# A change to a kernel

A Trainium2 kernel in raw Bass. Each change is traced through the code before it is run; then its result is given, and at the end why.

## The inputs

From the reference program:

~~~python
kernel_name = 'mk_sandwich_d2_jaxref_r8_f2eb36'
~~~

The reference program's inputs, by name, type and shape:

~~~text
L0_attn_hidden: float32 [8, 512, 128]
L0_attn_Wk: float32 [32, 128]
L0_attn_Wv: float32 [32, 128]
L0_attn_Wq: float32 [32, 128]
L0_attn_Wo: float32 [128, 32]
L0_attn_ckw: float32 [32, 4]
L0_attn_ckb: float32 [32]
L0_attn_cvw: float32 [32, 4]
L0_attn_cvb: float32 [32]
L0_attn_cqw: float32 [32, 4]
L0_attn_cqb: float32 [32]
L0_attn_mW1: float32 [32, 32]
L0_attn_mW2: float32 [32, 32]
L0_attn_aW: float32 [32, 128]
L0_attn_ab: float32 [32]
L0_attn_eW: float32 [32, 128]
L0_attn_eb: float32 [32]
L0_attn_tW: float32 [32, 128]
L0_attn_tb: float32 [32]
L0_attn_norm_g: float32 [128]
L0_attn_gW: float32 [128, 128]
L0_attn_gb: float32 [128]
L0_ffn_gate_w: float32 [8, 128]
L0_ffn_beta: float32 [8]
L0_ffn_gate_proj_w: float32 [8, 128, 256]
L0_ffn_up_proj_w: float32 [8, 128, 256]
L0_ffn_down_proj_w: float32 [8, 256, 128]
L0_ffn_shared_gate_w: float32 [1, 128, 256]
L0_ffn_shared_up_w: float32 [1, 128, 256]
L0_ffn_shared_down_w: float32 [1, 256, 128]
L1_attn_gamma: float32 [128]
L1_attn_beta: float32 [128]
L1_attn_W_in: float32 [256, 128]
L1_attn_conv_w: float32 [128, 1, 3]
L1_attn_W_x: float32 [32, 128]
L1_attn_W_dt: float32 [128, 128]
L1_attn_b_dt: float32 [128]
L1_attn_A_log: float32 [128, 16]
L1_attn_D_param: float32 [128]
L1_attn_W_out: float32 [128, 128]
L1_ffn_ln_gamma: float32 [128]
L1_ffn_ln_beta: float32 [128]
L1_ffn_router_w: float32 [8, 128]
L1_ffn_gate_up_w: float32 [8, 512, 128]
L1_ffn_down_w: float32 [8, 128, 256]
~~~

## The kernel

This version passes the check below. Parts that the changes do not touch are left out, as marked.

~~~python
from contextlib import ExitStack, contextmanager
import numpy as np
import concourse.bass as bass
from concourse import mybir
F32 = mybir.dt.float32
BF16 = mybir.dt.bfloat16
I32 = mybir.dt.int32
ALU = mybir.AluOpType
ACT = mybir.ActivationFunctionType
AX = mybir.AxisListType.X
P = 128
BATCH, SEQ, H = 8, 512, 128
# ... lines 13 to 15 left out
GROUPS, B4 = 2, 4
D = 32
CHUNK = 64
CHUNKS = SEQ // CHUNK
# ... lines 20 to 26 left out
PARTS = [
    ("proj", 6 * D), ("gate", H), ("gate_b", H), ("norm_g", H), ("wo", B4 * H),
    ("conv_w", 12), ("conv_b", 3), ("bias3", 3), ("mem", 2 * D),
# ... lines 30 to 32 left out
    ("ident", P), ("quad", P), ("neg_i", CHUNK), ("mean_bd", P), ("mean_sel", B4 * 64),
# ... lines 34 to 36 left out
AT = {}
# ... lines 38 to 42 left out
class Count:
    def __init__(self):
        self.base, self.k = 0, 0
    def one(self):
        self.k += 1
        return 1
    @property
    def now(self):
        return self.base + self.k
    @contextmanager
    def loop(self, eng, n, per):
        start = self.now
        with eng.Fori(0, n) as i:
            self.base, self.k = start + i * per, 0
# ... lines 57 to 63 stand in the diff
    with ctx:
        def sb(name, shape, dt=F32):
            return ctx.enter_context(nc.sbuf_tensor(name, shape, dt))
        def sem(name):
            return ctx.enter_context(nc.semaphore(name))
        xres = sb("xres", [P, TILES, H])
        pk = sb("pk", [P, PACKED])
        def par(name, a=0, b=None):
            at, width = AT[name]
            return pk[:, at + a:at + (width if b is None else b)]
# ... lines 74 to 78 left out
        def carve(name, shape, dt=F32):
            n = int(np.prod(shape[1:])) // (2 if dt == BF16 else 1)
            a = scratch[:, carved[0]:carved[0] + n]
            carved[0] += n
            assert carved[0] <= SCRATCH, (name, carved[0])
            if dt != F32:
                a = a.bitcast(dt)
            axes = " ".join(f"a{k}" for k in range(1, len(shape)))
            if len(shape) == 2:
                return a
            return a.rearrange(f"p ({axes}) -> p {axes}", **{f"a{k}": shape[k] for k in range(1, len(shape))})
        ident, quad = par("ident"), par("quad")
# ... lines 91 to 99 left out
        bank = ctx.enter_context(nc.psum_tensor("bank", [P, 8, 512], F32))
        S = {}
        def sg(name):
            if name not in S:
                S[name] = sem(name)
# ... lines 105 to 110 stand in the diff
            s = st[:, lo:hi, :]
            nc.vector.tensor_tensor(lnt[:, 0, 0:n], s[:, :, 1], s[:, :, 4], ALU.add).then_inc(v_step, cv.one())
            nc.vector.tensor_tensor(lnt[:, 1, 0:n], s[:, :, 1], s[:, :, 4], ALU.subtract).then_inc(v_step, cv.one())
            nc.vector.tensor_tensor(lnt[:, 2, 0:n], s[:, :, 2], s[:, :, 5], ALU.add).then_inc(v_step, cv.one())
            v.wait_ge(v_step, cv.now)
# ... lines 116 to 119 left out
            v.wait_ge(v_step, cv.now)
            if twice:
                nc.vector.tensor_tensor(var[:, lo:hi], lnt[:, 1, 0:n], lnt[:, 2, 0:n], ALU.add).then_inc(v_step, cv.one())
                v.wait_ge(v_step, cv.now)
# ... lines 124 to 163 left out
        def prep_gpsimd(pool):
            nc.gpsimd.memset(zeros[:, :], 0.0).then_inc(sg("zeros_ready"), 1)
            nc.gpsimd.memset(pow_c[:, :], -0.5).then_inc(p_step, cp.one())
            pool.wait_ge(p_step, cp.now)
            rsqrts(0, 16)
            rsqrts(16, 32)
        def prep_vector(v):
            v.sem_inc(sg("gt_free"), 1)
            v.sem_inc(sg("pre_free"), 1)
# ... lines 173 to 176 left out
            for g in range(GROUPS):
# ... lines 178 to 180 left out
                v.wait_ge(v_step, cv.now)
                moments(v, g * 16, g * 16 + 16)
            v.wait_ge(sg("rstd_ready"), 2)
            with cv.loop(v, GROUPS, 9) as g:
                def gate_add(b4):
                    v.wait_ge(sg("gt_done"), g * B4 + b4 + 1)
                    nc.vector.tensor_tensor(
                        gate_t[:, bass.ds(g * 16 + b4 * TPB, TPB), :],
                        bank[:, GB, :].rearrange("p (j c) -> p j c", j=TPB),
                        gb_n[:, None, :].broadcast_to([P, TPB, H]), ALU.add).then_inc(sg("gt_free"), 1)
                for b4 in range(B4):
                    v.wait_ge(sg("xn_free"), g * B4 + b4 + 1)
                    for j in range(TPB):
                        t = g * 16 + b4 * TPB + j
                        i = nc.vector.tensor_scalar(xn[:, b4 % 2, j, :], xres[:, t, :], mean[:, bass.ds(t, 1)],
                                                    rstd[:, bass.ds(t, 1)], ALU.subtract, ALU.mult)
                    i.then_inc(sg("xn_ready"), 1)
                    if b4 >= 1:
                        gate_add(b4 - 1)
                gate_add(B4 - 1)
                v.wait_ge(sg("pre_ready"), g + 1)
                for tap in range(4):
                    for kind in range(3):
                        src = pre[:, kind, tap:tap + SEQ]
                        dst = kvq[:, kind, g, :]
                        w = par("conv_w", kind * 4 + tap, kind * 4 + tap + 1)
                        if tap == 0:
                            i = nc.vector.tensor_scalar(dst, src, w, par("conv_b", kind, kind + 1), ALU.mult, ALU.add)
                        else:
                            i = nc.vector.scalar_tensor_tensor(dst, src, w, dst, ALU.mult, ALU.add)
                        if tap < 3:
                            i.then_inc(v_step, cv.one())
                    if tap < 3:
                        v.wait_ge(v_step, cv.now)
# ... lines 215 to 219 left out
            starts = lambda a: a.rearrange("p (c t) -> p c t", t=CHUNK)[:, :, 0:1]
# ... lines 221 to 228 left out
            v.wait_ge(v_step, cv.now)
            nc.vector.tensor_copy(starts(tmp(2)), starts(tmp(0))).then_inc(v_step, cv.one())
            nc.vector.tensor_copy(starts(tmp(3)), starts(tmp(1))).then_inc(v_step, cv.one())
            v.wait_ge(v_step, cv.now)
            nc.vector.memset(starts(tmp(0)), 0.0).then_inc(v_step, cv.one())
            nc.vector.memset(starts(tmp(1)), 0.0).then_inc(v_step, cv.one())
            v.wait_ge(v_step, cv.now)
            nc.vector.tensor_tensor_scan(flat(e_st), tmp(0), tmp(2), 0.0, ALU.mult, ALU.add).then_inc(v_step, cv.one())
            nc.vector.tensor_tensor_scan(flat(w_st), tmp(1), tmp(3), 0.0, ALU.mult, ALU.add).then_inc(v_step, cv.one())
            v.wait_ge(v_step, cv.now)
            nc.vector.tensor_tensor_scan(flat(b_st), tmp(1), flat(e_st), 0.0, ALU.mult, ALU.add).then_inc(v_step, cv.one())
            v.wait_ge(v_step, cv.now)
# ... lines 241 to 244 left out
            v.wait_ge(v_step, cv.now)
            v.sem_inc(sg("bank_free"), 1)
# ... lines 247 to 249 left out
            nc.vector.scalar_tensor_tensor(
                yco.rearrange("p (c t) -> p c t", t=CHUNK),
                bank[:, 4:8, :].rearrange("p b n -> p (b n)").rearrange("p (c t) -> p c t", t=CHUNK), 0.1,
                par("neg_i")[:, None, :].broadcast_to([P, 4 * CHUNKS, CHUNK]),
                ALU.mult, ALU.mult).then_inc(v_step, cv.one())
            v.wait_ge(v_step, cv.now)
            nc.vector.tensor_tensor_scan(xco, eta_c, yco, 0.0, ALU.mult, ALU.add).then_inc(v_step, cv.one())
            v.wait_ge(v_step, cv.now)
            nc.vector.tensor_tensor_scan(yco, keep_c, xco, 0.0, ALU.mult, ALU.add).then_inc(sg("coef_ready"), 1)
        def prep_tensor(pe):
            pe.sem_inc(sg("xn_free"), 2)
            pe.sem_inc(sg("xT_free"), 2)
            pe.wait_ge(sg("packed_in"), 16)
            pe.wait_ge(sg("gw_ready"), 1)
            with pe.Fori(0, GROUPS) as g:
                for b4 in range(B4):
                    u = g * B4 + b4
                    pe.wait_ge(sg("xn_ready"), u + 1)
                    for j in range(TPB):
                        i = nc.tensor.transpose(bank[:, TB, j * P:(j + 1) * P], xn[:, b4 % 2, j, :], ident)
# ... lines 270 to 272 left out
                    for j in range(TPB):
                        i = nc.tensor.matmul(bank[:, GB, j * H:(j + 1) * H], xT[:, b4 % 2, j * P:(j + 1) * P],
                                             gw_n[:, :], start=True, stop=True)
                    i.then_inc(sg("gt_done"), 1)
                    if b4 == 0:
                        pe.wait_ge(sg("kinds_free"), g + 1)
                    for kind in range(6):
                        i = nc.tensor.matmul(bank[D * b4:D * b4 + D, 2 + kind, :], par("proj", kind * D, kind * D + D),
                                             xT[:, b4 % 2, :], start=True, stop=True)
# ... lines 282 to 284 left out
            for k, s in enumerate((sge, sga)):
# ... lines 286 to 288 left out
            def spread(s, at):
                for b4 in range(B4):
                    for g in range(GROUPS):
                        i = nc.tensor.matmul(bank[64 * g:64 * g + 64, at + b4, :], par("mean_sel", b4 * 64, b4 * 64 + 64),
# ... lines 293 to 300 left out
        def prep_scalar(act):
            act.sem_inc(sg("kinds_free"), 1)
# ... lines 303 to 305 left out
            for n in range(2):
                for h in range(HALVES):
                    act.dma_start(rows_d[n][h].rearrange("(s p) c -> p s c", p=P),
                                  zeros[:, None, :].broadcast_to([P, HALF_SLOTS, H])).then_inc(sg("zeroed"), 16)
            act.wait_ge(sg("packed_in"), 16)
            act.wait_ge(sg("pre_zero"), 1)
            with act.Fori(0, GROUPS) as g:
                for b4 in range(B4):
                    u = g * B4 + b4
                    act.wait_ge(sg("xn_free"), u + 3)
                    act.wait_ge(sg("xT_free"), u + 1)
                    nc.scalar.activation(xT[:, b4 % 2, :], bank[:, TB, :], ACT.Identity).then_inc(sg("xT_ready"), 1)
                act.wait_ge(sg("xT_free"), g * B4 + B4 + 2)
                act.wait_ge(sg("pre_free"), g + 1)
                for kind in range(3):
                    i = nc.scalar.activation(pre[:, kind, 3:3 + SEQ], bank[:, 2 + kind, :], ACT.Identity)
                i.then_inc(sg("pre_ready"), 1)
                nc.scalar.activation(sga[:, g, :], bank[:, 5, :], ACT.Sigmoid, bias=par("bias3", 0, 1))
                nc.scalar.activation(sge[:, g, :], bank[:, 6, :], ACT.Sigmoid, bias=par("bias3", 1, 2))
                nc.scalar.activation(tabs[:, g, :], bank[:, 7, :], ACT.Abs, bias=par("bias3", 2, 3))
                nc.scalar.activation(tlin[:, g, :], bank[:, 7, :], ACT.Identity,
# ... lines 327 to 329 left out
            act.wait_ge(a_step, ca.now)
            nc.scalar.activation(tabs[:, :, :], tabs[:, :, :], ACT.Ln, bias=1.0).then_inc(sg("theta_parts"), 1)
        ks = carve("ks", [P, 2, GROUPS, CHUNK])
        vs = carve("vs", [P, 2, GROUPS, CHUNK])
        qx = carve("qx", [P, 2, GROUPS, B4, CHUNK])
        qa = carve("qa", [P, 2, GROUPS, CHUNK])
        qb = carve("qb", [P, 2, GROUPS, CHUNK])
        kh = carve("kh", [P, 2, P])
        vt = carve("vt", [P, P])
# ... lines 339 to 345 stand in the diff
        sig = carve("sig", [P, P])
        dsilu = carve("dsilu", [P, P])
        hT = carve("hT", [P, 2, GROUPS, CHUNK])
        eT = carve("eT", [P, GROUPS, CHUNK])
        p1 = carve("p1", [P, B4, CHUNK])
        p2 = carve("p2", [P, B4, CHUNK])
        sig2 = carve("sig2", [P, GROUPS, CHUNK])
        h2 = carve("h2", [P, GROUPS, CHUNK])
        h2x = carve("h2x", [P, GROUPS, B4, CHUNK])
        h2a = carve("h2a", [P, GROUPS, CHUNK])
        h2b = carve("h2b", [P, GROUPS, CHUNK])
        wc = carve("wc", [P, GROUPS, 2, D])
        sc = carve("sc", [P, GROUPS, 2, D])
        sd = carve("sd", [P, GROUPS, 2, D])
        wx = carve("wx", [P, 2, GROUPS * 2, B4, D])
# ... lines 361 to 370 stand in the diff
            return bass.ds(i * CHUNK, CHUNK)
        def expand(dst, src):
            return nc.vector.tensor_tensor(
                dst, src[:, :, :, :].rearrange("p g k d -> p (g k) d")[:, :, None, :].broadcast_to([P, 4, B4, D]),
                quad4[:, None, :, :].broadcast_to([P, 4, B4, D]), ALU.mult)
        def chunks_on(eng, step):
            step(0, 0, True, False)
            with eng.Fori(0, (CHUNKS - 2) // 2) as r:
                step(2 * r + 1, 1, True, True)
                step(2 * r + 2, 0, True, True)
            step(CHUNKS - 1, 1, True, True)
            step(CHUNKS, 0, False, True)
        def recur_gpsimd(pool):
            pool.wait_ge(sg("coef_ready"), 1)
            def stage(i, p):
                nc.gpsimd.tensor_copy(ks[:, p], kvq[:, 0, :, at(i)])
                nc.gpsimd.tensor_copy(vs[:, p], kvq[:, 1, :, at(i)])
                for g in range(GROUPS):
                    nc.gpsimd.tensor_tensor(qx[:, p, g], kvq[:, 2, g, at(i)][:, None, :].broadcast_to([P, B4, CHUNK]),
                                            quad_t.broadcast_to([P, B4, CHUNK]), ALU.mult)
                nc.gpsimd.tensor_tensor(qa[:, p], kvq[:, 2, :, at(i)], w_st[:, :, at(i)], ALU.mult)
                nc.gpsimd.tensor_tensor(qb[:, p], kvq[:, 2, :, at(i)], b_st[:, :, at(i)],
                                        ALU.mult).then_inc(sg("staged"), 1)
            def step(i, p, chain, back):
                if back:
                    pool.wait_ge(sg("h2_ready"), i)
                    nc.gpsimd.tensor_tensor(h2a[:, :, :], h2[:, :, :], w_st[:, :, at(i - 1)], ALU.mult)
                    nc.gpsimd.tensor_tensor(h2b[:, :, :], h2[:, :, :], b_st[:, :, at(i - 1)],
                                            ALU.mult).then_inc(sg("h2ab"), 1)
# ... lines 400 to 411 stand in the diff
                    if back:
                        pool.wait_ge(sg("r1_done"), i)
                    stage(i + 1, 1 - p)
                step(i, p, chain, back)
# ... lines 416 to 421 stand in the diff
                    nc.scalar.activation(sig[:, :], bank[:, A_B, 0:P], ACT.Sigmoid).then_inc(sg("sig_ready"), 1)
# ... lines 423 to 449 stand in the diff
                nc.vector.tensor_copy(wc[:, g], par("mem").rearrange("p (k d) -> p k d", k=2)).then_inc(v_step, cv.one())
            nc.vector.memset(sc[:, :, :, :], 0.0).then_inc(v_step, cv.one())
            v.wait_ge(v_step, cv.now)
# ... lines 453 to 524 stand in the diff
                expand(wx[:, 1 - p], wc).then_inc(sg("wx_ready"), 1)
                for g in range(GROUPS):
                    nc.vector.scalar_tensor_tensor(sc[:, g], sc[:, g], last(e_st, g), fresh(g, 0),
                                                   ALU.mult, ALU.add).then_inc(v_step, cv.one())
                v.wait_ge(v_step, cv.now)
# ... lines 530 to 544 stand in the diff
                step(2 * r + 2, 0, True, True)
            step(CHUNKS - 1, 1, True, True)
            step(CHUNKS, 0, False, True)
# ... lines 548 to 572 stand in the diff
                    pe.wait_ge(sg("wx_ready"), i + 1)
                    for g in range(GROUPS):
                        j = nc.tensor.matmul(bank[64 * g:64 * g + 64, A_B, 0:P], ks[:, p, g, :], w(p, g, 0),
                                             start=True, stop=True)
                    j.then_inc(sg("a_done"), 1)
                    for k, src in enumerate((ks, vs)):
# ... lines 579 to 626 stand in the diff
                            for b4 in range(B4):
                                j = nc.tensor.matmul(
                                    bank[D * b4:D * b4 + D, G_B + g, 64 * k:64 * k + 64],
# ... lines 630 to 635 stand in the diff
            for n in range(GROUPS * TPB):
                g, j = divmod(n, TPB)
                if n >= 2:
                    pe.wait_ge(sg("o_read"), n - 1)
                nc.tensor.matmul(bank[:, n % 2, :], ret[:, g, j * P:(j + 1) * P], par("wo"),
                                 start=True, stop=True).then_inc(sg("o_done"), 1)
        tiles = lambda a: a[:, :].rearrange("p (t c) -> p t c", t=TILES)
        o_all = tiles(big[2])
        carved[0] = 0
        o_sq = kvq[:, :, :, :].rearrange("p k g n -> p (k g) n")
        def post_scalar(act):
            o5 = o_all.rearrange("p (g b j) c -> p g b j c", g=GROUPS, b=B4)
            for n in range(GROUPS * TPB):
                g, j = divmod(n, TPB)
                act.wait_ge(sg("o_done"), n + 1)
                src = bank[:, n % 2, :].rearrange("p (b c) -> p b c", b=B4)
                nc.scalar.activation(o5[:, g, :, j, :], src, ACT.Identity)
# ... lines 653 to 655 left out
        def post_vector(v):
            s4 = st[:, :, 0].rearrange("p (g b j) -> p g b j", g=GROUPS, b=B4)
            for n in range(GROUPS * TPB):
                g, j = divmod(n, TPB)
                v.wait_ge(sg("o_read"), n + 1)
                nc.vector.tensor_reduce(s4[:, g, :, j], o_sq[:, n % 2, :].rearrange("p (b c) -> p b c", b=B4),
                                        AX, ALU.add).then_inc(sg("sq_read"), 1)
# ... lines 663 to 665 left out
            v.wait_ge(sg("rstd_ready"), n_asked[0])
            def gated(b):
                for t in range(b * TPB, (b + 1) * TPB):
                    i = nc.vector.scalar_tensor_tensor(o_all[:, t, :], o_all[:, t, :], rstd[:, t:t + 1],
                                                       gate_t[:, t, :], ALU.mult, ALU.mult)
# ... lines 671 to 679 stand in the diff
            vdo(v, i)
        def flow_vector(v, src, finish, twice, follow, lag):
            branch, fresh = {}, {}
            for s in range(BATCH + 2 + lag):
# ... lines 684 to 686 left out
                if 0 <= s - 1 < BATCH:
# ... lines 688 to 690 left out
                    for t in range(b * TPB, (b + 1) * TPB):
                        i = nc.vector.tensor_scalar(src[:, t, :], src[:, t, :], mean[:, t:t + 1], rstd[:, t:t + 1],
                                                    ALU.subtract, ALU.mult)
                    vdo(v, i)
                    vdo(v, nc.vector.tensor_tensor(xres[:, four, :], xres[:, four, :], src[:, four, :], ALU.add))
# ... lines 696 to 756 left out
        def route_scalar(act, n, half):
            for b in range(BATCH):
# ... lines 759 to 761 left out
                nc.scalar.activation(turned(n, b), bank[:, T0 + b % 2, :], ACT.Identity).then_inc(sg("xb_ready"), 1)
# ... lines 763 to 765 left out
        def route_tensor(pe, n):
            pe.wait_ge(sg("o_read"), GROUPS * TPB)
            def rank(h):
                pe.wait_ge(sg("hot_ready"), n * HALVES + h + 1)
                for k, w in enumerate(("before", "ones")):
# ... lines 771 to 774 left out
            for s in range(BATCH + 1):
                if s < BATCH:
# ... lines 777 to 779 left out
                    for j in range(TPB):
                        i = nc.tensor.transpose(bank[:, T0 + s % 2, j * P:(j + 1) * P], rows_of[n][:, s * TPB + j, :], ident)
# ... lines 782 to 794 left out
        def half_of(h):
            tl = slice(h * HALF, (h + 1) * HALF)
            return tl, (lambda a: a[:, tl, :]), (lambda a: a[:, tl, None].broadcast_to([P, HALF, EXPERTS]))
        def choose(v, dst, h):
            tl, of, wide = half_of(h)
            vdo(v, nc.vector.tensor_reduce(m32[:, 0, tl], of(key), AX, ALU.max))
            vdo(v, nc.vector.tensor_tensor(of(t8), of(key), wide(m32[:, 0]), ALU.is_equal))
            vdo(v, nc.vector.tensor_tensor(of(t8), of(t8), par("rank8")[:, None, :].broadcast_to([P, HALF, EXPERTS]),
                                           ALU.mult))
            vdo(v, nc.vector.tensor_reduce(m32[:, 0, tl], of(t8), AX, ALU.max))
            vdo(v, nc.vector.tensor_tensor(of(dst), of(t8), wide(m32[:, 0]), ALU.is_equal))
        def place_vector(v, n, h):
# ... lines 807 to 811 left out
            for k in range(2):
                vdo(v, nc.vector.tensor_tensor(of(t8), of(hot[k]), of(pr), ALU.mult))
                vdo(v, nc.vector.tensor_reduce(gain[:, k, tl], of(t8), AX, ALU.add))
# ... lines 815 to 823 left out
            vdo(v, nc.vector.tensor_tensor(c8, csum[:, :, HALF - 1:HALF].broadcast_to([P, EXPERTS, HALF]),
                                           par("edge", 0, HALF)[:, None, :].broadcast_to([P, EXPERTS, HALF]), ALU.is_gt))
            vdo(v, nc.vector.tensor_reduce(e8[:, 0, :], c8, AX, ALU.add))
            vdo(v, nc.vector.tensor_tensor_scan(e8[:, 1, :], par("ones", 0, EXPERTS), e8[:, 0, :], 0.0,
                                                ALU.mult, ALU.add))
            vdo(v, nc.vector.tensor_tensor(e8[:, 2, :], e8[:, 1, :], e8[:, 0, :], ALU.subtract))
            vdo(v, nc.vector.tensor_scalar(e8[:, 3, :], e8[:, 2, :], float(P), None, ALU.mult))
            vdo(v, nc.vector.tensor_tensor(of(t8b), csum[:, :, :].rearrange("p e t -> p t e"), total, ALU.subtract))
            vdo(v, nc.vector.tensor_tensor(of(t8b), of(t8b), before, ALU.add))
            vdo(v, nc.vector.tensor_tensor(of(t8b), of(t8b), e8[:, 3, :][:, None, :].broadcast_to([P, HALF, EXPERTS]),
# ... lines 834 to 844 left out
        def scatter_gpsimd(pool, n, src):
            pool.wait_ge(sg("zeroed"), 16 * 2 * HALVES)
            for h in range(HALVES):
                pool.wait_ge(sg("rows_ready"), n * HALVES + h + 1)
                for t in range(h * HALF, (h + 1) * HALF):
# ... lines 850 to 852 left out
                    for k in range(2):
                        nc.gpsimd.indirect_dma_start(
                            rows_d[n][h][:, :], bass.IndirectOffsetOnAxis(ap=row_of[:, k, t:t + 1], axis=0),
                            src[k][:, t, :], None).then_inc(sg(f"sorted{h}"), 16)
        def gather_gpsimd(pool, n, dst, flow):
            def gather(h, t):
                for k in range(2):
# ... lines 860 to 862 left out
                    ).then_inc(sg(f"back{t // TPB}"), 16)
# ... lines 864 to 896 left out
        def shared_scalar(act):
            act.sem_inc(sg("acc_ready"), 2)
# ... lines 899 to 916 left out
        def shared_vector(v):
            v.sem_inc(sg("hs_ready"), 1)
# ... lines 919 to 939 left out
        def experts_tensor(pe, n):
# ... lines 941 to 947 left out
            def slot(s, m, r):
# ... lines 949 to 952 left out
                if has(s, 0):
                    if m % 4 == 0:
                        pe.wait_ge(sg(f"rows_in{m // 4}"), dma0 + (r + 1) * 16)
                    nc.tensor.transpose(bank[:, XT + m % 2, 0:P], xr[:, m // 4, m % 4, :], ident).then_inc(sg("x_turned"), 1)
# ... lines 957 to 982 left out
        def experts_scalar(act, n):
            at0 = n * SLOTS
            dma0 = n * 16 * (SLOTS // 8)
            def slot(s, m, r):
                if has(s, 0):
                    need(act, "x_turned", s + 1, at0)
                    need(act, "gu_done", s - 1, at0)
                    nc.scalar.activation(xT2[:, m % 2, :], bank[:, XT + m % 2, 0:P], ACT.Identity).then_inc(sg("xT_in"), 1)
# ... lines 991 to 995 left out
                if has(s, 2):
# ... lines 997 to 999 left out
                    nc.scalar.activation(hTb[:, o, :], bank[:, HT + o, 0:MID], ACT.Identity).then_inc(sg("hT_in"), 1)
# ... lines 1001 to 1059 left out
        def moe0_vector(v):
# ... lines 1061 to 1063 left out
            def combine(b):
                v.wait_ge(sg(f"back{b}"), 16 * 2 * TPB)
# ... lines 1066 to 1073 left out
        def moe0_scalar(act):
            def half(h):
                tl, of, _ = half_of(h)
                act.wait_ge(sg("lg_out"), (h + 1) * BATCH // HALVES)
                nc.scalar.activation(of(pr), of(lg), ACT.Sigmoid).then_inc(sg("pr_ready"), 1)
# ... lines 1079 to 1123 left out
        def ssm_start(v):
# ... lines 1125 to 1127 left out
            v.sem_inc(sg("cv_free"), 2)
        def ssm_slot_vector(v, s, asked):
# ... lines 1130 to 1139 left out
            if in_batch(s, 2):
                b, p = s - 2, s % 2
                v.wait_ge(sg("bc_first"), b + 1)
                nc.vector.tensor_tensor(bcr[0:ROWS, p], bank[0:ROWS, 7, :], bch[0:ROWS, p], ALU.subtract).then_inc(sg("bc_rest"), 1)
# ... lines 1144 to 1152 left out
            if in_batch(s, 2):
                b, p = s - 2, s % 2
                v.wait_ge(sg("bc_second"), b + 1)
                nc.vector.tensor_tensor(at_b(bc3, b)[64:ROWS], bcr[64:ROWS, p], bcm[64:ROWS, p], ALU.subtract).then_inc(sg("bc_third"), 1)
# ... lines 1157 to 1160 left out
        def ssm_prep_tensor(pe):
            pe.sem_inc(sg("f_turned"), 2)
# ... lines 1163 to 1184 left out
        def ssm_prep_scalar(act):
            act.sem_inc(sg("z_ready"), 2)
            act.sem_inc(sg("xz_free"), 2)
            act.sem_inc(sg("xc_ready"), 2)
            act.sem_inc(sg("bc_read"), 1)
            act.wait_ge(sg("xxp_zero"), 1)
            def slot(s, p):
                if in_batch(s, 2):
                    b = s - 2
                    act.wait_ge(sg("dtbc_done"), b + 1)
                    act.sem_inc(sg("act_go"), 1)
                    nc.scalar.activation(at_b(bc3, b)[0:32], bank[0:32, 7, :], ACT.Identity)
                    nc.scalar.activation(bch[0:ROWS, p], bank[0:ROWS, 7, :], ACT.Identity).then_inc(sg("bc_first"), 1)
# ... lines 1198 to 1202 left out
                if in_batch(s, 2):
# ... lines 1204 to 1207 left out
                    act.sem_inc(sg("bc_read"), 1)
                    nc.scalar.activation(at_b(bc3, b)[32:64], bcr[32:64, p], ACT.Identity)
                    nc.scalar.activation(bcm[64:ROWS, p], bcr[64:ROWS, p], ACT.Identity).then_inc(sg("bc_second"), 1)
                if in_batch(s, 1):
                    b = s - 1
                    act.wait_ge(sg("cv_done"), b + 1)
                    act.sem_inc(sg("cv_free"), 1)
                    nc.scalar.activation(at_b(xc, b), cvd[:, 1 - p], ACT.Silu).then_inc(sg("xc_ready"), 1)
                if in_batch(s, 0):
                    act.wait_ge(sg("xz_done"), s + 1)
                    act.sem_inc(sg("xz_free"), 1)
                    act.wait_ge(sg("cv_free"), s + 1)
                    nc.scalar.activation(xxp[:, p, 1:SEQ + 1], bank[:, 2 + p, :], ACT.Identity).then_inc(sg("xx_ready"), 1)
# ... lines 1221 to 1225 left out
            act.wait_ge(a_step, ca.now)
# ... lines 1227 to 1280 left out
        def scan_scalar(act):
            act.wait_ge(sg("dt_ready"), 2)
            def batch(b, back):
                for s in range(STATE):
                    u = b * STATE + s
                    need(act, "state_ready", u - 1)
                    act.sem_inc(sg("act_go"), 1)
# ... lines 1288 to 1290 left out
                    nc.scalar.activation(cs[:, s % 2], bank[:, CB + s % 2, :], ACT.Identity).then_inc(sg("cs_ready"), 1)
# ... lines 1292 to 1353 left out
        def place1(v, h):
# ... lines 1355 to 1358 left out
            nc.vector.tensor_tensor(of(key), of(lg), wide(m32[:, 0]), ALU.subtract).then_inc(sg("key_ready"), 1)
# ... lines 1360 to 1373 left out
        def moe1_vector(v):
# ... lines 1375 to 1382 left out
            for s in range(BATCH + 1):
                if s < BATCH:
                    four = slice(s * TPB, (s + 1) * TPB)
                    v.wait_ge(sg(f"back{s}"), 2 * 16 * 2 * TPB)
# ... lines 1387 to 1517 left out
    for name, (at, width) in AT.items():
# ... lines 1519 to 1542 left out
~~~

## The check

Each version is built for the chip and then run in the instruction-level simulator with its race detector on. The run must end, and the outputs must be finite and agree with the reference within bounds. A version can fail by a data race, a semaphore race, a deadlock, NaN or inf, wrong values, a read of memory that it has not written, or a refusal by the build. The simulator fills memory that was never written with NaN and refuses most reads of bytes that still belong to an earlier tile.

## Change 1, to the kernel above

~~~diff
--- before.py
+++ after.py
@@ -57,7 +57,7 @@
             yield i
             assert self.k == per, f"{self.k} increments in a round, {per} said"
         self.base, self.k = start + n * per, 0
-STEPS_V = 15
+STEPS_V = 19
 SCRATCH = 20500
 def build(nc, x_d, packed_d, up0_d, down0_d, up1_d, down1_d, out_d):
     ctx = ExitStack()
@@ -105,6 +105,9 @@
             return S[name]
         v_step, p_step, a_step = sg("v_step"), sg("p_step"), sg("a_step")
         cv, cp, ca = Count(), Count(), Count()
+        def vdo(v, i):
+            i.then_inc(v_step, cv.one())
+            v.wait_ge(v_step, cv.now)
         def moments(v, lo, hi, twice=False):
             n = hi - lo
             lnt = lnts[:, n_asked[0] % 2]
@@ -339,7 +342,9 @@
         de = carve("de", [P, 2, P])
         dec = carve("dec", [P, 2, 2, P])
         dexy = carve("dexy", [P, 2, 2, P])
+        cxy = carve("cxy", [P, 2, B4])
         sq = carve("sq", [P, 2, P])
+        sqe = carve("sqe", [P, P])
         skh = carve("skh", [P, 2, B4])
         sde = carve("sde", [P, 2, B4])
         cl = carve("cl", [P, 3, B4])
@@ -361,10 +366,13 @@
         sx = carve("sx", [P, 2, GROUPS * 2, B4, D])
         w2x = carve("w2x", [P, 2, GROUPS, P])
         ret = carve("ret", [P, GROUPS, SEQ])
-        A_B, KV_B, SC_B, TR_B, PD_B, G_B, W2_B = 0, 1, 2, 3, 4, 5, 7
+        A_B, KV_B, SC_B, TR_B, G_B, R_B = 0, 1, 2, 3, 4, 6
         y5 = yco.rearrange("p (b c t) -> p b c t", b=B4, c=CHUNKS)
         x5 = xco.rearrange("p (b c t) -> p b c t", b=B4, c=CHUNKS)
         quad_t = quad4[:, :, 0:1]
+        w2_bank = bank[:, KV_B, 256:512]
+        pred_at, dh_at = bank[:, TR_B, 256:384], bank[:, TR_B, 384:512]
+        r_bank = bank[:, R_B:R_B + 2, 0:128].rearrange("p g (k t) -> p g k t", k=2)
         def grp(a, g):
             return a[64 * g:64 * g + 64]
         def at(i):
@@ -400,12 +408,6 @@
                 if chain:
                     pool.wait_ge(sg("norm_ready"), i + 1)
                     nc.gpsimd.tensor_tensor(cl[:, 2, :], cl[:, 1, :], pow_c[:, 0:B4], ALU.pow).then_inc(sg("clip_ready"), 1)
-                    pool.wait_ge(sg("dec_ready"), i + 1)
-                    nc.gpsimd.tensor_tensor(
-                        dexy[:, :, 0, :].rearrange("p k (b d) -> p k b d", b=B4),
-                        dec[:, p].rearrange("p k (b d) -> p k b d", b=B4),
-                        x5[:, :, i, CHUNK - 1:CHUNK][:, None, :, :].broadcast_to([P, 2, B4, D]),
-                        ALU.mult).then_inc(sg("dx_ready"), 1)
             stage(0, 0)
             def both(i, p, chain, back):
                 if chain and not (isinstance(i, int) and i == CHUNKS - 1):
@@ -416,6 +418,9 @@
             chunks_on(pool, both)
         def recur_scalar(act):
             act.wait_ge(sg("coef_ready"), 1)
+            def turned_w2(p):
+                nc.scalar.activation(w2x[:, p], w2_bank.rearrange("p (g n) -> p g n", g=2),
+                                     ACT.Identity).then_inc(sg("w2_ready"), 1)
             def step(i, p, chain, back):
                 if chain:
                     act.wait_ge(sg("a_done"), i + 1)
@@ -423,27 +428,25 @@
                     act.wait_ge(sg("kv_done"), i + 1)
                     nc.scalar.activation(kh[:, 0, :], bank[:, KV_B, 0:P], ACT.Identity)
                     nc.scalar.activation(vt[:, :], bank[:, KV_B, P:2 * P], ACT.Identity).then_inc(sg("kv_ready"), 1)
+                if back:
+                    act.wait_ge(sg("r1_done"), i)
+                    nc.scalar.activation(sig2[:, :, :], r_bank[:, :, 0, :], ACT.Sigmoid).then_inc(sg("sig2_ready"), 1)
+                if chain:
                     act.wait_ge(sg("hT_done"), i + 1)
                     nc.scalar.activation(hT[:, p], bank[:, TR_B, 0:P].rearrange("p (g t) -> p g t", g=2),
                                          ACT.Identity).then_inc(sg("hT_ready"), 1)
                 if chain and back:
                     act.wait_ge(sg("w2_done"), i + 1)
-                    nc.scalar.activation(w2x[:, p], bank[:, W2_B, 0:2 * P].rearrange("p (g n) -> p g n", g=2),
-                                         ACT.Identity).then_inc(sg("w2_ready"), 1)
-                if back:
-                    act.wait_ge(sg("r1_done"), i)
-                    nc.scalar.activation(sig2[:, :, :], bank[:, G_B:G_B + 2, 0:CHUNK], ACT.Sigmoid).then_inc(sg("sig2_ready"), 1)
+                    turned_w2(p)
                 if chain:
                     act.wait_ge(sg("eT_done"), i + 1)
                     nc.scalar.activation(eT[:, :, :], bank[:, TR_B, P:2 * P].rearrange("p (g t) -> p g t", g=2),
                                          ACT.Identity).then_inc(sg("eT_ready"), 1)
                 if back:
                     act.wait_ge(sg("r3_done"), i)
-                    nc.scalar.activation(ret[:, :, at(i - 1)], bank[:, G_B:G_B + 2, CHUNK:2 * CHUNK],
-                                         ACT.Identity).then_inc(sg("ret_ready"), 1)
+                    nc.scalar.activation(ret[:, :, at(i - 1)], r_bank[:, :, 1, :], ACT.Identity).then_inc(sg("ret_ready"), 1)
             act.wait_ge(sg("w2_done"), 1)
-            nc.scalar.activation(w2x[:, 0], bank[:, W2_B, 0:2 * P].rearrange("p (g n) -> p g n", g=2),
-                                 ACT.Identity).then_inc(sg("w2_ready"), 1)
+            turned_w2(0)
             chunks_on(act, step)
         def recur_vector(v):
             for g in range(GROUPS):
@@ -453,72 +456,72 @@
             v.wait_ge(sg("coef_ready"), 1)
             expand(sx[:, 0], sc)
             expand(wx[:, 0], wc).then_inc(sg("wx_ready"), 1)
-            def chain_a(i, p):
+            heads = lambda a: a.rearrange("p k (b d) -> p k b d", b=B4)
+            def hidden(i, p, first):
                 v.wait_ge(sg("sig_ready"), i + 1)
                 a = bank[:, A_B, 0:P]
-                v.wait_ge(sg("hT_done"), i) if not (isinstance(i, int) and i == 0) else None
+                if not first:
+                    v.wait_ge(sg("hT_done"), i)
                 nc.vector.tensor_tensor(kh[:, 1, :], a, sig[:, :], ALU.mult).then_inc(sg("h_ready"), 1)
                 v.wait_ge(sg("h_ready"), i + 1)
-                nc.vector.scalar_tensor_tensor(dsilu[:, :], a, 1.0, kh[:, 1, :], ALU.add, ALU.subtract).then_inc(v_step, cv.one())
-                v.wait_ge(v_step, cv.now)
+                vdo(v, nc.vector.scalar_tensor_tensor(dsilu[:, :], a, 1.0, kh[:, 1, :], ALU.add, ALU.subtract))
                 nc.vector.tensor_tensor(dsilu[:, :], dsilu[:, :], sig[:, :], ALU.mult).then_inc(v_step, cv.one())
                 v.wait_ge(sg("kv_ready"), i + 1)
-                nc.vector.tensor_tensor(sq[:, :, :], kh[:, :, :], kh[:, :, :], ALU.mult).then_inc(v_step, cv.one())
-                v.wait_ge(v_step, cv.now)
-                nc.vector.tensor_reduce(skh[:, :, :], sq[:, :, :].rearrange("p k (b d) -> p k b d", b=B4), AX,
-                                        ALU.add).then_inc(v_step, cv.one())
+                vdo(v, nc.vector.tensor_tensor(sq[:, :, :], kh[:, :, :], kh[:, :, :], ALU.mult))
+                nc.vector.tensor_reduce(skh[:, :, :], heads(sq[:, :, :]), AX, ALU.add).then_inc(v_step, cv.one())
                 v.wait_ge(sg("pred_done"), i + 1)
-                nc.vector.tensor_tensor(de[:, 1, :], bank[:, PD_B, 0:P], vt[:, :], ALU.subtract).then_inc(sg("e_ready"), 1)
-            def back_a(i):
+                nc.vector.tensor_tensor(de[:, 1, :], pred_at, vt[:, :], ALU.subtract).then_inc(sg("e_ready"), 1)
+            def read_hidden(i):
                 v.wait_ge(sg("sig2_ready"), i)
-                nc.vector.tensor_tensor(h2[:, :, :], bank[:, G_B:G_B + 2, 0:CHUNK], sig2[:, :, :],
-                                        ALU.mult).then_inc(sg("h2_ready"), 1)
+                nc.vector.tensor_tensor(h2[:, :, :], r_bank[:, :, 0, :], sig2[:, :, :], ALU.mult).then_inc(sg("h2_ready"), 1)
                 v.wait_ge(sg("h2_ready"), i)
                 nc.vector.tensor_tensor(h2x[:, :, :, :], h2[:, :, None, :].broadcast_to([P, GROUPS, B4, CHUNK]),
                                         quad_t[:, None, :, :].broadcast_to([P, GROUPS, B4, CHUNK]),
                                         ALU.mult).then_inc(sg("h2x_ready"), 1)
-            def chain_b(i, p):
+            def e_norm(i):
+                v.wait_ge(sg("e_ready"), i + 1)
+                vdo(v, nc.vector.tensor_tensor(sqe[:, :], de[:, 1, :], de[:, 1, :], ALU.mult))
+                vdo(v, nc.vector.tensor_reduce(sde[:, 1, :], sqe[:, :].rearrange("p (b d) -> p b d", b=B4), AX, ALU.add))
+                vdo(v, nc.vector.tensor_tensor(sde[:, 1, :], sde[:, 1, :], skh[:, 1, :], ALU.mult))
+            def norms(i, p):
                 v.wait_ge(sg("dh_done"), i + 1)
-                nc.vector.tensor_tensor(de[:, 0, :], bank[:, PD_B, P:2 * P], dsilu[:, :], ALU.mult).then_inc(v_step, cv.one())
-                v.wait_ge(v_step, cv.now)
-                v.wait_ge(sg("e_ready"), i + 1)
-                nc.vector.tensor_tensor(sq[:, :, :], de[:, :, :], de[:, :, :], ALU.mult).then_inc(v_step, cv.one())
-                v.wait_ge(v_step, cv.now)
-                nc.vector.tensor_reduce(sde[:, :, :], sq[:, :, :].rearrange("p k (b d) -> p k b d", b=B4), AX,
-                                        ALU.add).then_inc(v_step, cv.one())
-                v.wait_ge(v_step, cv.now)
-                nc.vector.tensor_tensor(sde[:, :, :], sde[:, :, :], skh[:, :, :], ALU.mult).then_inc(v_step, cv.one())
-                v.wait_ge(v_step, cv.now)
-                nc.vector.tensor_tensor(cl[:, 0, :], sde[:, 0, :], sde[:, 1, :], ALU.add).then_inc(v_step, cv.one())
-                v.wait_ge(v_step, cv.now)
+                vdo(v, nc.vector.tensor_tensor(de[:, 0, :], dh_at, dsilu[:, :], ALU.mult))
+                vdo(v, nc.vector.tensor_tensor(sqe[:, :], de[:, 0, :], de[:, 0, :], ALU.mult))
+                vdo(v, nc.vector.tensor_reduce(sde[:, 0, :], sqe[:, :].rearrange("p (b d) -> p b d", b=B4), AX, ALU.add))
+                vdo(v, nc.vector.tensor_tensor(sde[:, 0, :], sde[:, 0, :], skh[:, 0, :], ALU.mult))
+                vdo(v, nc.vector.tensor_tensor(cl[:, 0, :], sde[:, 0, :], sde[:, 1, :], ALU.add))
                 nc.vector.tensor_scalar(cl[:, 1, :], cl[:, 0, :], 25.0, None, ALU.max).then_inc(sg("norm_ready"), 1)
-            def back_b(i):
+            def read_weights(i, chain):
                 v.wait_ge(sg("s2_done"), i)
-                nc.vector.tensor_tensor(p2[:, :, :], bank[:, SC_B, 0:256].rearrange("p (b t) -> p b t", b=B4),
+                if chain:
+                    v.wait_ge(sg("s1_done"), i + 1)
+                nc.vector.tensor_tensor(p2[:, :, :], bank[:, SC_B, 256:512].rearrange("p (b t) -> p b t", b=B4),
                                         y5[:, :, i - 1, :], ALU.mult).then_inc(sg("p2_ready"), 1)
-            def chain_c(i, p):
+            def update(i, p):
                 v.wait_ge(sg("s1_done"), i + 1)
                 nc.vector.tensor_tensor(p1[:, :, :], bank[:, SC_B, 0:256].rearrange("p (b t) -> p b t", b=B4),
                                         y5[:, :, i, :], ALU.mult).then_inc(sg("p1_ready"), 1)
                 v.wait_ge(sg("clip_ready"), i + 1)
-                nc.vector.tensor_tensor(
-                    dec[:, p].rearrange("p k (b d) -> p k b d", b=B4),
-                    de[:, :, :].rearrange("p k (b d) -> p k b d", b=B4),
-                    cl[:, 2, :][:, None, :, None].broadcast_to([P, 2, B4, D]), ALU.mult).then_inc(sg("dec_ready"), 1)
-                v.wait_ge(sg("dec_ready"), i + 1)
-                nc.vector.tensor_tensor(
-                    dexy[:, :, 1, :].rearrange("p k (b d) -> p k b d", b=B4),
-                    dec[:, p].rearrange("p k (b d) -> p k b d", b=B4),
-                    y5[:, :, i, CHUNK - 1:CHUNK][:, None, :, :].broadcast_to([P, 2, B4, D]),
-                    ALU.mult).then_inc(sg("dy_ready"), 1)
+                for w, coef in enumerate((x5, y5)):
+                    j = nc.vector.tensor_tensor(cxy[:, w, :, None], coef[:, :, i, CHUNK - 1:CHUNK], cl[:, 2, :, None],
+                                                ALU.mult)
+                vdo(v, j)
+                for k in range(2):
+                    j = nc.vector.tensor_tensor(
+                        heads(dexy[:, k]), de[:, k, :].rearrange("p (b d) -> p b d", b=B4)[:, None, :, :].broadcast_to([P, 2, B4, D]),
+                        cxy[:, :, :, None].broadcast_to([P, 2, B4, D]), ALU.mult)
+                j.then_inc(sg("dxy_ready"), 1)
+                nc.vector.tensor_tensor(heads(dec[:, p]), heads(de[:, :, :]),
+                                        cl[:, 2, :][:, None, :, None].broadcast_to([P, 2, B4, D]),
+                                        ALU.mult).then_inc(sg("dec_ready"), 1)
                 v.wait_ge(sg("g_done"), i + 1)
                 last = lambda a, g: a[:, g, bass.ds(i * CHUNK + CHUNK - 1, 1)]
                 fresh = lambda g, w: bank[:, G_B + g, 0:128].rearrange("p (k w d) -> p k w d", k=2, w=2)[:, :, w, :]
                 for g in range(GROUPS):
                     nc.vector.scalar_tensor_tensor(sd[:, g], sc[:, g], last(b_st, g), fresh(g, 1),
                                                    ALU.mult, ALU.add).then_inc(v_step, cv.one())
-                v.wait_ge(v_step, cv.now)
                 for g in range(GROUPS):
+                    v.wait_ge(v_step, cv.now - 1)
                     nc.vector.scalar_tensor_tensor(wc[:, g], wc[:, g], last(w_st, g), sd[:, g],
                                                    ALU.mult, ALU.add).then_inc(v_step, cv.one())
                 v.wait_ge(v_step, cv.now)
@@ -530,15 +533,16 @@
                 expand(sx[:, 1 - p], sc).then_inc(sg("sx_ready"), 1)
             def step(i, p, chain, back):
                 if chain:
-                    chain_a(i, p)
+                    hidden(i, p, not back)
                 if back:
-                    back_a(i)
+                    read_hidden(i)
                 if chain:
-                    chain_b(i, p)
+                    e_norm(i)
+                    norms(i, p)
                 if back:
-                    back_b(i)
+                    read_weights(i, chain)
                 if chain:
-                    chain_c(i, p)
+                    update(i, p)
             step(0, 0, True, False)
             with cv.loop(v, (CHUNKS - 2) // 2, 2 * STEPS_V) as r:
                 step(2 * r + 1, 1, True, True)
@@ -548,25 +552,26 @@
         def recur_tensor(pe):
             def flip_w2(p):
                 for g in range(GROUPS):
-                    i = nc.tensor.transpose(bank[:, W2_B, g * P:(g + 1) * P],
+                    i = nc.tensor.transpose(w2_bank[:, g * P:(g + 1) * P],
                                             wx[:, p, 2 * g + 1].rearrange("p b d -> p (b d)"), ident)
                 i.then_inc(sg("w2_done"), 1)
             def w(p, g, k):
                 return wx[:, p, 2 * g + k].rearrange("p b d -> p (b d)")
             def s(p, g, k):
                 return sx[:, p, 2 * g + k].rearrange("p b d -> p (b d)")
-            def back_sum(p, k, src, pair, a, b, col):
+            def read_out(p, k, src, a, b):
                 for g in range(GROUPS):
-                    o = bank[:, G_B + g, col:col + CHUNK]
+                    o = r_bank[:, g, k, :]
                     nc.tensor.matmul(o, w(p, g, k), a[:, g, :], start=True, stop=False)
                     nc.tensor.matmul(o, s(p, g, k), b[:, g, :], start=False, stop=True)
                     for b4 in range(B4):
-                        i = nc.tensor.matmul(bank[D * b4:D * b4 + D, G_B + g, col:col + CHUNK],
-                                             grp(dec[:, p, pair, D * b4:D * b4 + D], g), grp(src[:, b4, :], g),
+                        i = nc.tensor.matmul(r_bank[D * b4:D * b4 + D, g, k, :],
+                                             grp(dec[:, p, k, D * b4:D * b4 + D], g), grp(src[:, b4, :], g),
                                              start=False, stop=True, skip_group_check=True)
                 return i
             pe.wait_ge(sg("wx_ready"), 1)
             flip_w2(0)
+            pe.wait_ge(sg("w2_ready"), 1)
             def step(i, p, chain, back):
                 if chain:
                     pe.wait_ge(sg("staged"), i + 1)
@@ -579,48 +584,41 @@
                         j = nc.tensor.transpose(bank[:, KV_B, k * P:(k + 1) * P],
                                                 src[:, p].rearrange("p g t -> p (g t)"), ident)
                     j.then_inc(sg("kv_done"), 1)
-                    if back:
-                        flip_w2(p)
-                if back:
-                    pe.wait_ge(sg("p1_ready"), i)
-                    pe.wait_ge(sg("sx_ready"), i)
-                    back_sum(1 - p, 0, p1, 0, qa[:, 1 - p], qb[:, 1 - p], 0).then_inc(sg("r1_done"), 1)
-                if chain:
                     pe.wait_ge(sg("h_ready"), i + 1)
                     nc.tensor.transpose(bank[:, TR_B, 0:P], kh[:, 1, :], ident).then_inc(sg("hT_done"), 1)
+                    if back:
+                        pe.wait_ge(sg("kv_ready"), i + 1)
+                        flip_w2(p)
                     pe.wait_ge(sg("hT_ready"), i + 1)
                     for g in range(GROUPS):
-                        j = nc.tensor.matmul(bank[64 * g:64 * g + 64, PD_B, 0:P], hT[:, p, g, :], w(p, g, 1),
+                        j = nc.tensor.matmul(pred_at[64 * g:64 * g + 64], hT[:, p, g, :], w(p, g, 1),
                                              start=True, stop=True)
                     j.then_inc(sg("pred_done"), 1)
                     pe.wait_ge(sg("e_ready"), i + 1)
                     nc.tensor.transpose(bank[:, TR_B, P:2 * P], de[:, 1, :], ident).then_inc(sg("eT_done"), 1)
+                    pe.wait_ge(sg("eT_ready"), i + 1)
+                    pe.wait_ge(sg("w2_ready"), i + 1)
+                    for g in range(GROUPS):
+                        j = nc.tensor.matmul(dh_at[64 * g:64 * g + 64], eT[:, g, :], w2x[:, p, g, :],
+                                             start=True, stop=True)
+                    j.then_inc(sg("dh_done"), 1)
                 if back:
                     pe.wait_ge(sg("h2x_ready"), i)
                     for g in range(GROUPS):
-                        j = nc.tensor.matmul(bank[64 * g:64 * g + 64, SC_B, 0:256], hT[:, 1 - p, g, :],
+                        j = nc.tensor.matmul(bank[64 * g:64 * g + 64, SC_B, 256:512], hT[:, 1 - p, g, :],
                                              h2x[:, g].rearrange("p b t -> p (b t)"), start=True, stop=True)
                     j.then_inc(sg("s2_done"), 1)
-                if chain:
-                    pe.wait_ge(sg("eT_ready"), i + 1)
-                    pe.wait_ge(sg("w2_ready"), i + 1)
-                    for g in range(GROUPS):
-                        j = nc.tensor.matmul(bank[64 * g:64 * g + 64, PD_B, P:2 * P], eT[:, g, :], w2x[:, p, g, :],
-                                             start=True, stop=True)
-                    j.then_inc(sg("dh_done"), 1)
-                if back:
-                    pe.wait_ge(sg("p2_ready"), i)
-                    pe.wait_ge(sg("h2ab"), i)
-                    back_sum(1 - p, 1, p2, 1, h2a, h2b, CHUNK).then_inc(sg("r3_done"), 1)
                 if chain:
                     for g in range(GROUPS):
                         j = nc.tensor.matmul(bank[64 * g:64 * g + 64, SC_B, 0:256], ks[:, p, g, :],
                                              qx[:, p, g].rearrange("p b t -> p (b t)"), start=True, stop=True)
                     j.then_inc(sg("s1_done"), 1)
-                    pe.wait_ge(sg("dx_ready"), i + 1)
-                    pe.wait_ge(sg("dy_ready"), i + 1)
-                    if back:
-                        pe.wait_ge(sg("ret_ready"), i)
+                if back:
+                    pe.wait_ge(sg("p2_ready"), i)
+                    pe.wait_ge(sg("h2ab"), i)
+                    read_out(1 - p, 1, p2, h2a, h2b).then_inc(sg("r3_done"), 1)
+                if chain:
+                    pe.wait_ge(sg("dxy_ready"), i + 1)
                     pe.sem_inc(sg("g_started"), 1)
                     for g in range(GROUPS):
                         for k in range(2):
@@ -630,6 +628,12 @@
                                     grp(kh[:, k, D * b4:D * b4 + D], g), grp(dexy[:, k, :, D * b4:D * b4 + D], g),
                                     start=True, stop=True)
                     j.then_inc(sg("g_done"), 1)
+                    pe.wait_ge(sg("p1_ready"), i + 1)
+                    pe.wait_ge(sg("dec_ready"), i + 1)
+                    if back:
+                        pe.wait_ge(sg("sx_ready"), i)
+                        pe.wait_ge(sg("ret_ready"), i)
+                    read_out(p, 0, p1, qa[:, p], qb[:, p]).then_inc(sg("r1_done"), 1)
             chunks_on(pe, step)
         def post_tensor(pe):
             pe.wait_ge(sg("ret_ready"), CHUNKS)
@@ -671,9 +675,6 @@
                 vdo(v, i)
                 stats(v, o_all, b)
             flow_vector(v, o_all, gated, False, lambda s, asked: route_slot_vector(v, 0, lead0, place0, s, asked), ROUTE_LAG)
-        def vdo(v, i):
-            i.then_inc(v_step, cv.one())
-            v.wait_ge(v_step, cv.now)
         def stats(v, src, b):
             for t in range(b * TPB, (b + 1) * TPB):
                 i = nc.vector.bn_stats(st[:, t, :], src[:, t, :])
~~~

### Trace

1. Hunks in order.
- `STEPS_V` goes from 15 to 19, and `vdo` moves up.
- New carves: `cxy`, `sqe`.
- Banks: G_B=4 (4, 5), R_B=6 (6, 7). `w2_bank` is bank 1 columns 256:512. `pred_at` and `dh_at` are bank 3 columns 256:384 and 384:512. `r_bank` is banks 6, 7 columns 0:128.
- GpSimd loses the `dexy` product, its `dec_ready` wait and `dx_ready`.
- ScalarE reads `sig2` from `r_bank` before the `hT` copy and gains `turned_w2`.
- VectorE splits into `hidden`, `read_hidden`, `e_norm`, `norms`, `read_weights`, `update`. New semaphore `dxy_ready`. `p2` reads bank 2 columns 256:512.
- TensorE: `read_out` replaces `back_sum`, the r1 read-out moves to the end of the chain step, `flip_w2` follows the hT transpose, and s2 and s1 run together.

2. Count of `v_step` per full step. `hidden` has 4. `e_norm` has 3. `norms` has 5. `update` has 1 (`vdo(v, j)`) + 2 (`sd`) + 2 (`wc`) + 2 (`sc`) = 7. The total is 19, which matches `STEPS_V = 19`. The old count is 4+5+6 = 15, which confirms the method.

3. The wait `v.wait_ge(v_step, cv.now - 1)`. After the two `sd` writes the count is n+2. For g=0 the wait is n+1, which covers `sd[:,0]`. After `wc[:,0]` the count is n+3, so g=1 waits for n+2, which covers `sd[:,1]`. Both reads follow their writers.

4. `cxy` loop: only the second product carries the increment. The Trainium skill, page "PSUM — Partial Sum Buffer", gives the VectorE queue as strict FIFO with increments firing on completion. Signalling on the last of a run is the usual form, and the same holds for `dxy_ready`. `cxy` is written before `dexy` reads it, and `sqe` is written before each reduce. `skh` is covered by the first `vdo` of `e_norm`. All these operands are in SBUF or take a single PSUM input.

5. Deadlock? TensorE step 0 runs a_done=1, kv_done=1, hT_done=1, pred_done, eT_done, dh_done, s1_done=1, g_done=1, then r1_done=1.
- In step i, ScalarE waits for `r1_done` ≥ i, which step i-1 raised.
- VectorE `read_hidden` needs `sig2_ready` ≥ i, which ScalarE gives before it waits for `hT_done`.
- TensorE waits for `h2x_ready` only after dh.
- `read_weights` needs s2_done and s1_done, and both come before TensorE's `p2_ready` wait.
- `ret_ready` ≥ i follows `r3_done` ≥ i, and TensorE issues that before the wait.
- `w2_done` ≥ i+1 needs `kv_ready` ≥ i+1, given earlier on ScalarE.
- Step 8 (back only) needs r1_done=8, raised in step 7.

No cycle is found.

6. Bank 1, `w2_bank` beside the k/v transposes. In step 0, `pe.wait_ge(sg("w2_ready"), 1)` precedes the kv transposes. In step i, `flip_w2(p)` waits for `kv_ready` ≥ i+1, so ScalarE has finished reading columns 0:256. The kv transposes of step i+1 follow the `w2_ready` ≥ i+1 wait before dh. Only TensorE and ScalarE touch the bank, and each handover has a wait.

7. Bank 3 now has three users: TensorE writes, ScalarE reads 0:256, and VectorE reads 256:512. The same skill page states that two engines on one bank and quadrant collide even at disjoint columns, reads against reads included. Step 0 by hand:
- hT transpose → `hT_done` → ScalarE read → `hT_ready` → pred matmuls → `pred_done` → VectorE read → `e_ready` → eT transpose → `eT_done` → ScalarE read → `eT_ready` → dh matmuls → `dh_done` → VectorE read in `norms`.
- The next hT transpose waits for `h_ready` ≥ 2, which VectorE raises after the `vdo` on the `dh_at` read.

The chain is strictly serial, so no two engines share bank 3 at once.

8. Bank 2, s2 in 256:512 and s1 in 0:256. VectorE reads `p2` after both `s2_done` ≥ i and `s1_done` ≥ i+1. The s2 write of step i+1 follows the waits `p2_ready` ≥ i and `p1_ready` ≥ i+1 of step i. In step 8, s2 follows `p1_ready` ≥ 8 of step 7. Each matmul is start and stop in one, and `start=True` clears written-bits but not data, so the s2 result survives s1.

9. Banks 6 and 7. r1 of step i writes k=0 after `ret_ready` ≥ i, so ScalarE's `ret` read is done. ScalarE's sigmoid read comes first, then VectorE's read after `sig2_ready`. r3 of step i+1 follows `h2x_ready` ≥ i+1, which comes after VectorE's read. Accumulation: each group g has its own bank, the first matmul covers 128 partitions with `start=True`, and the four later ones add on set bits. In the prep phase, bank 6 and bank 7 are last read by the `yco` product, ordered before `coef_ready` by `v_step` waits.

10. Does r1 of chunk i read valid operands at its new place? It reads `wx[:,p]`, `sx[:,p]`, `qa[:,p]`, `qb[:,p]`, `dec[:,p]` and `p1`.
- `sx[:,p]` was written in step i-1 as increment i, and the wait is `sx_ready` ≥ i. For i=0, `sx[:,0]` is written just before the instruction that raises `wx_ready`=1.
- VectorE writes `wx[:,1-p]` and `sx[:,1-p]` in step i after `g_done` ≥ i+1. r3 of step i reads those slots but precedes the g matmuls, and matmuls complete in program order.
- `p1` is rewritten in step i+1 after `s1_done` ≥ i+2, later than r1 in TensorE order.
- `dec[:,p]` is next written in step i+2.

These are the same chunk's values the old code used one step later.

11. GpSimd staging. `stage(i+1, 1-p)` waits for `r1_done` ≥ i, raised at the end of step i-1. That wait covers every TensorE read of slot 1-p, including s1 and r1 of chunk i-1. `h2a` and `h2b` are rewritten after `h2_ready` ≥ i+1, which follows `r1_done` ≥ i+1, later than r3 of step i. `h2` is rewritten after `sig2_ready` ≥ i+1, through the same chain past TensorE's `h2ab` ≥ i wait.

12. Banks 4 and 5, and the remaining buffers. The g matmuls of step i+1 follow `dxy_ready` ≥ i+2, which comes after VectorE's `sc` reads and their `v_step` wait. `kh[:,0]` is rewritten after `kv_done` ≥ i+2, which follows the g matmuls. `hT[:,p]` alternates slots. `cl[:,2]` is rewritten after `norm_ready` ≥ i+2. `de` is rewritten in `hidden` of step i+1, after several `v_step` waits that follow the `dec` product.

13. Values. `dexy[:,k,w]` = `de[k]` × coef_w × `cl[2]`, with w=0 for `x5` and w=1 for `y5`. That equals the old `dec` × coef up to rounding. The split norm gives the same `sde` sum.

14. Space. The new carves add 8 + 128 = 136 words to `scratch`. The starting offset `carved[0]` is set in lines left out, so the total against 20500 cannot be formed.

15. No fault was followed to a failure. The open risks are the scratch assertion and the race detector's reading of FIFO completion. The riskiest new access is VectorE's `dh_at` read in shared bank 3. It is closed by `v.wait_ge(sg("dh_done"), i + 1)` before it and `pe.wait_ge(sg("h_ready"), i + 1)` after it. The version should pass.

Verdict before the run: it passes the check (chance of passing: 80 in 100).

### Result

The version passed the check.

## Why change 1 passed

A near version failed with a data race:

~~~text
PsumBankConflict: PSUM bank conflict (core 0): PE WRITE(bank) and the earlier Activation READ(bank) both use PSUM bank 1, partitions 0-31, and nothing orders them: the earlier instruction is Activation instruction #31 and engine PE is only synchronized with Activation instructions through #30.
Prior Instruction I-7631 : ACT Activation wait:S[w2_done]>=1 out=[dt.float32@scratch_set+18736:[[20500, 128], [1, 256]]] in=[dt.float32@bank_set+768:[[4096, 128], [1, 256]], 0, 1, 0] func=ActivationFunctionType.Identity  update:S[w2_ready]++1
[cut]
~~~

From that version to this one (the hunks that bear on the fault; 8 others are left out):

~~~diff
--- before.py
+++ after.py
@@ -367,10 +367,11 @@
         w2x = carve("w2x", [P, 2, GROUPS, P])
         ret = carve("ret", [P, GROUPS, SEQ])
-        A_B, KV_B, SC_B, TR_B, PD_B, G_B, R_B = 0, 1, 2, 3, 4, 5, 7
+        A_B, KV_B, SC_B, TR_B, G_B, R_B = 0, 1, 2, 3, 4, 6
         y5 = yco.rearrange("p (b c t) -> p b c t", b=B4, c=CHUNKS)
         x5 = xco.rearrange("p (b c t) -> p b c t", b=B4, c=CHUNKS)
         quad_t = quad4[:, :, 0:1]
         w2_bank = bank[:, KV_B, 256:512]
-        r_bank = bank[:, R_B, :].rearrange("p (g k t) -> p g k t", g=GROUPS, k=4)
+        pred_at, dh_at = bank[:, TR_B, 256:384], bank[:, TR_B, 384:512]
+        r_bank = bank[:, R_B:R_B + 2, 0:128].rearrange("p g (k t) -> p g k t", k=2)
         def grp(a, g):
             return a[64 * g:64 * g + 64]
@@ -570,4 +572,5 @@
             pe.wait_ge(sg("wx_ready"), 1)
             flip_w2(0)
+            pe.wait_ge(sg("w2_ready"), 1)
             def step(i, p, chain, back):
                 if chain:
@@ -585,8 +588,9 @@
                     nc.tensor.transpose(bank[:, TR_B, 0:P], kh[:, 1, :], ident).then_inc(sg("hT_done"), 1)
                     if back:
+                        pe.wait_ge(sg("kv_ready"), i + 1)
                         flip_w2(p)
                     pe.wait_ge(sg("hT_ready"), i + 1)
                     for g in range(GROUPS):
-                        j = nc.tensor.matmul(bank[64 * g:64 * g + 64, PD_B, 0:P], hT[:, p, g, :], w(p, g, 1),
+                        j = nc.tensor.matmul(pred_at[64 * g:64 * g + 64], hT[:, p, g, :], w(p, g, 1),
                                              start=True, stop=True)
                     j.then_inc(sg("pred_done"), 1)
~~~

The weakest place is PSUM bank 1. The change moves the w2 transposes into `w2_bank = bank[:, KV_B, 256:512]`, beside the k/v transposes in columns 0:256. The deciding rule comes from the Trainium skill, page "PSUM — Partial Sum Buffer": two engines on one bank and quadrant collide even at disjoint columns.

The near version's message names the earlier access: the ScalarE `Identity` read of 256 columns that waits `w2_done>=1` and raises `w2_ready`, which is `turned_w2(0)`. The PE write is not printed; it is likely a k/v transpose of step 0. There TensorE waited only for `staged` and `wx_ready` before writing bank 1, and neither follows that read. This version adds `pe.wait_ge(sg("w2_ready"), 1)` after `flip_w2(0)`, which orders them. In the earlier kernel the w2 result sat alone in bank 7 (`W2_B`).

The reverse handover is `pe.wait_ge(sg("kv_ready"), i + 1)` before `flip_w2(p)`, which lets ScalarE finish reading columns 0:256. Its removal alone is not run. In later steps the `w2_ready` ≥ i+1 wait before the dh matmuls covers the next k/v transposes. The run was on the simulator only.

On a chip. No chip run of this version is shown, and a pass in the simulator leaves that open.

The trace in hindsight. Step 6 decided it: it named `pe.wait_ge(sg("w2_ready"), 1)` and the `kv_ready` wait as the handovers on bank 1, the bank of the near version's conflict. Step 15 ranked bank 3 as the riskiest access instead.

One count in step 9 is off: in `read_out` five matmuls, not four, follow the `start=True` one in each group, namely the `s(p, g, k)` matmul and the four per-`b4` ones. All five add on set bits, so the step's conclusion holds.

Step 14 rested on left-out lines; the pass shows that the 136 extra words fit `SCRATCH`. Step 9's remark on the prep-phase readers of banks 6 and 7 also leaned partly on left-out lines. The result settles, for the simulator, that the race detector accepts one increment on the last instruction of a VectorE run (step 4).

To carry over. When a change packs a second result into a PSUM bank that another engine reads, check every handover by bank, not by column. Include the prologue before the loop, where the waits of a full step have not yet run.
